# A change to a kernel

A Trainium2 kernel in raw Bass. Each change is traced through the code before it is run; then its result is given, and at the end why.

## The inputs

From the reference program:

~~~python
kernel_name = 'mk_adaln_d2_jaxref_r8_1eb60a'
~~~

The reference program's inputs, by name, type and shape:

~~~text
L0_attn_x: float32 [1, 2048, 128]
L0_attn_Wq: float32 [128, 128]
L0_attn_Wk: float32 [128, 128]
L0_attn_Wv: float32 [128, 128]
L0_attn_Wo: float32 [128, 128]
L0_attn_Wbet: float32 [128, 16]
L0_attn_Wf: float32 [128, 16]
L0_attn_norm_w: float32 [128]
L0_ffn_qw: float32 [128, 128]
L0_ffn_qb: float32 [128]
L0_ffn_kw: float32 [128, 32]
L0_ffn_kb: float32 [32]
L0_ffn_vw: float32 [128, 32]
L0_ffn_vb: float32 [32]
L0_ffn_ow: float32 [128, 128]
L0_ffn_ob: float32 [128]
L0_ffn_gate_w: float32 [128, 8]
L0_ffn_w1: float32 [8, 128, 256]
L0_ffn_w2: float32 [8, 256, 128]
L0_ffn_norm1_w: float32 [128]
L0_ffn_norm2_w: float32 [128]
L0_c: float32 [1, 128]
L0_wmod: float32 [128, 768]
L1_attn_Wq: float32 [8, 128, 128]
L1_attn_bq: float32 [8, 128]
L1_attn_Wk: float32 [8, 128, 128]
L1_attn_bk: float32 [8, 128]
L1_attn_Wv: float32 [8, 128, 128]
L1_attn_bv: float32 [8, 128]
L1_attn_Wo: float32 [8, 128, 128]
L1_attn_bo: float32 [8, 128]
L1_attn_ln1_s: float32 [8, 128]
L1_attn_ln1_b: float32 [8, 128]
L1_attn_Wf1: float32 [8, 128, 512]
L1_attn_bf1: float32 [8, 512]
L1_attn_Wf2: float32 [8, 512, 128]
L1_attn_bf2: float32 [8, 128]
L1_attn_ln2_s: float32 [8, 128]
L1_attn_ln2_b: float32 [8, 128]
L1_ffn_gate_w: float32 [8, 128]
L1_ffn_w1: float32 [8, 128, 352]
L1_ffn_w2: float32 [8, 352, 128]
L1_ffn_w3: float32 [8, 128, 352]
L1_c: float32 [1, 128]
L1_wmod: float32 [128, 768]
~~~

## The kernel

This version passes the check below. Parts that the changes do not touch are left out, as marked.

~~~python
import math
import struct
from contextlib import ExitStack
import concourse.bass as bass
from concourse import mybir
F32 = mybir.dt.float32
BF16 = mybir.dt.bfloat16
I32 = mybir.dt.int32
ALU = mybir.AluOpType
ACT = mybir.ActivationFunctionType
AX = mybir.AxisListType
P = 128
T = 2048
D = 128
NT = T // P
CH = 512
NC = T // CH
TPC = CH // P
# ... lines 19 to 22 left out
NB, FB = 8, 512
# ... lines 24 to 34 left out
def build(nc, A, out):
    ctx = ExitStack()
    with ctx:
# ... lines 38 to 41 left out
        PS = ctx.enter_context(nc.psum_tensor("PS", [P, 8, CH], F32))
# ... lines 43 to 46 left out
        HT = sb("HT", [P, T])
        ident = sb("ident", [P, P])
# ... lines 49 to 59 left out
        lnz1 = sb("lnz1", [P, 1])
# ... lines 61 to 70 left out
        def norm_set(tag, **kw):
            s = {n: sem(f"s_{n}{tag}") for n in ("stat", "rstd", "normed", "normg", "turned", "feat", "tok") if n not in kw}
# ... lines 73 to 80 left out
        def ts_(c):
            return slice(TPC * c, TPC * c + TPC)
        def cs(c):
            return slice(CH * c, CH * c + CH)
        def norm_stats(v, chain, S_, src, c, eps, rms):
            for t in tiles(c):
                last = v.bn_stats(st[:, t, :], src[:, t, :])
# ... lines 88 to 97 left out
        def norm_rstd(g, chain, S_, k, c, rms):
# ... lines 99 to 102 left out
            g.tensor_tensor(nb[:, a], nm1[:, a], rs[:, a], ALU.mult).then_inc(S_["rstd"], 1)
        def norm_pow(g, S_, k, c):
            g.wait_ge(S_["stat"], upto(k, c))
            g.tensor_tensor(rs[:, ts_(c)], vh[:, ts_(c)], mhalf[:, ts_(c)], ALU.pow).then_inc(S_["rstd"], 1)
        def v_norm_apply(v, S_, src, k, c):
            v.wait_ge(S_["rstd"], upto(k, c))
            for t in tiles(c):
                last = v.tensor_scalar(XN[:, t, :], src[:, t, :], ag[:, t, 0:1], rs[:, t:t + 1], ALU.subtract, ALU.mult)
            last.then_inc(S_["normed"], 1)
        def norm_apply(a, S_, src, k, c):
            a.wait_ge(S_["rstd"], upto(k, c))
            for t in tiles(c):
                last = a.activation(XN[:, t, :], src[:, t, :], ACT.Identity, scale=rs[:, t:t + 1],
                                    bias=nb[:, t:t + 1])
            last.then_inc(S_["normed"], 1)
        def norm_turn(pe, S_, k, c, free=None):
# ... lines 119 to 122 left out
            for j, t in enumerate(tiles(c)):
                last = pe.transpose(PS[:, 7, P * j:P * j + P], XN[:, t, :], ident[:, :])
            last.then_inc(S_["turned"], 1)
        def norm_feat(a, S_, k, c, scale, bias):
            a.wait_ge(S_["turned"], upto(k, c))
            return a.activation(HT[:, cs(c)], PS[:, 7, :], ACT.Identity, scale=scale, bias=bias).then_inc(S_["feat"], 1)
        def norm_tok(v, chain, S_, k, c, scale, bias):
            v.wait_ge(S_["normg"], upto(k, c))
            a = ts_(c)
            m = v.tensor_tensor(H[:, a, :], XN[:, a, :], scale.unsqueeze(1).to_broadcast([P, TPC, D]), ALU.mult)
            if bias is not None:
                chain.link(m)
                m = v.tensor_tensor(H[:, a, :], H[:, a, :], bias.unsqueeze(1).to_broadcast([P, TPC, D]), ALU.add)
# ... lines 136 to 196 left out
        def heads(x):
            return slice(HH * x, HH * x + HH)
# ... lines 199 to 216 left out
        def g_pre(g, chain):
            chain.link(g.memset(ident[:, :], 0.0))
# ... lines 219 to 221 left out
            g.memset(lnz1[:, :], -0.5 * math.log(1e-6))
            g.memset(mhalf[:, :], -0.5)
            chain.link(g.memset(eps1[:, :], 1e-6))
            g.affine_select(out=ident[:, :], in_=ident[:, :], compare_op=ALU.not_equal, fill=1.0,
# ... lines 226 to 241 left out
        def pe_turn_x(pe, c):
# ... lines 243 to 246 left out
            for j, t in enumerate(tiles(c)):
                last = pe.transpose(PS[:, 6 + c % 2, P * j:P * j + P], XN[:, t, :], ident[:, :])
            last.then_inc(SM["turned"], 1)
        def pe_qkv(pe, c):
            pe.wait_ge(s_w0, 7 * 16)
            pe.wait_ge(SM["feat"], c + 1)
            for s in tiles(c):
# ... lines 254 to 256 left out
                pe.matmul(PS[:, s % 4, 0:NQ + D], HT[:, P * s:P * s + P], WC[:, :], start=True, stop=True).then_inc(s_amm, 1)
# ... lines 258 to 269 left out
        def act_feat_x(a, c):
            a.wait_ge(SM["turned"], c + 1)
            a.wait_ge(s_modv, 1)
            a.activation(HT[:, cs(c)], PS[:, 6 + c % 2, :], ACT.Identity, scale=modc[:, 0, 1:2], bias=modc[:, 0, 0:1]).then_inc(SM["feat"], 1)
# ... lines 274 to 408 left out
        def act_state(a):
            for s in range(NT):
                for x in range(2):
                    a.wait_ge(s_state, hx(s, x))
                    for h in range(HH * x, HH * x + HH):
                        n = 2 * D + H0 + h
                        last = a.activation(AS[:, :, h, :], SS[s % 2][:, :, h, :], ACT.Copy, scale=SG[:, s, n:n + 1])
# ... lines 416 to 433 left out
        def pe_w(pe, s, x):
            pe.wait_ge(s_pr, hx(s, x))
            for i in range(HD):
                pe.matmul(PS[:, x, 0:HH * SCOL], ident[:, :], PR[:, i, heads(x), :].rearrange("p h c -> p (h c)"), start=i == 0, stop=False,
                          skip_group_check=True)
            pe.matmul(PS[:, x, 0:HH * SCOL].rearrange("p (h c) -> p h c", h=HH)[:, :, 0:HD], ident[:, :],
                      V0[:, s, HH * HD * x:HH * HD * (x + 1)].rearrange("p (h c) -> p h c", h=HH),
                      start=False, stop=True, skip_group_check=True).then_inc(s_w, 1)
        def pe_o(pe, s, x):
# ... lines 443 to 445 left out
            for i in range(HD):
                last = pe.matmul(PS[:, 2 + s % 2, HH * SCOL * x:HH * SCOL * (x + 1)], ident[:, :],
# ... lines 448 to 458 left out
        def pe_spread(pe, k):
# ... lines 460 to 464 left out
            for n in range(4):
# ... lines 466 to 472 left out
                last = pe.transpose(PS[:, 4 + k % 4, P * n:P * n + P], m, ident[:, :])
            last.then_inc(s_rt, 1)
        def pe_chain(pe):
# ... lines 476 to 484 left out
            for j in range(HD):
                last = pe.transpose(PS[:, j // 4, P * (j % 4):P * (j % 4) + P], SH[:, :, j], ident[:, :])
# ... lines 487 to 495 left out
        def act_spread(a, k):
            a.wait_ge(s_rt, k + 1)
            a.wait_ge(s_qs, hx(NT - 2, 1))
            a.activation(big[:, CH * k:CH * k + CH], PS[:, 4 + k % 4, :], ACT.Copy).then_inc(s_ra, 1)
# ... lines 500 to 512 left out
        def v_chain(v, chain):
# ... lines 514 to 516 left out
            for k in range(0, NR, 2):
# ... lines 518 to 522 left out
                v.tensor_copy(big[:, CH * k:CH * k + CH], PS[:, 4 + k % 4, :]).then_inc(s_rv, 1)
# ... lines 524 to 536 left out
        def pe_corr(pe, s):
# ... lines 538 to 540 left out
            pe.matmul(o, ident[:, :], O[:, s, :, 0:HD], start=True, stop=False, skip_group_check=True)
            pe.wait_ge(s_cp, s + 1)
            for j in range(n):
                last = pe.matmul(o, ident[:, :], CP[s % 3][:, j, :, :].rearrange("p h c -> p (h c)"), start=False, stop=j == n - 1,
                                 skip_group_check=True)
            last.then_inc(s_cs, 1)
        def pe_turn_o(pe, c):
# ... lines 548 to 550 left out
            for j, t in enumerate(tiles(c)):
                last = pe.transpose(PS[:, c % 2, P * j:P * j + P], Y[:, t, :], ident[:, :])
            last.then_inc(s_ot, 1)
        def pe_proj_o(pe, c):
# ... lines 555 to 557 left out
            for j, t in enumerate(tiles(c)):
                last = pe.matmul(PS[:, 2 + c % 2, P * j:P * j + P], HT[:, P * t:P * t + P], Wo0[:, :], start=True, stop=True)
# ... lines 560 to 573 left out
        def act_rt(a, c):
            a.wait_ge(s_on2, c + 1)
            g = slice(TPC * H0 * c, TPC * H0 * (c + 1))
            a.activation(kn2[:, g], kn2[:, g], ACT.Sqrt).then_inc(s_osq, 1)
        def act_ht(a, c):
            a.wait_ge(s_ot, c + 1)
            a.activation(HT[:, cs(c)], PS[:, c % 2, :], ACT.Copy).then_inc(s_otc, 1)
# ... lines 581 to 605 left out
        def v_sums(v, chain, c):
            v.wait_ge(s_sq, c + 1)
            g = slice(TPC * H0 * c, TPC * H0 * (c + 1))
            chain.link(v.tensor_reduce(kn2[:, g], KN[:, ts_(c), :].rearrange("p s (h i) -> p (s h) i", i=HD), AX.X, ALU.add))
            v.tensor_scalar(kn2[:, g], kn2[:, g], 1.0 / HD, 1e-6, ALU.mult, ALU.add).then_inc(s_on2, 1)
        def v_scale(v, chain, c):
            v.wait_ge(s_osq, c + 1)
            g = slice(TPC * H0 * c, TPC * H0 * (c + 1))
# ... lines 614 to 659 left out
        KP = tmpb[:, 3 * T:3 * T + 3 * CH].rearrange("p (a n) -> p a n", a=3)
        PB = tmpb[:, 0:4 * T].bitcast(F32).rearrange("p (b j n) -> p b j n", b=2, j=REP)
        AO = tmpb[:, 4 * T:6 * T].bitcast(F32).rearrange("p (s d) -> p s d", s=NT)
        PV = sb("PV", [P, CH], F32, b0)
# ... lines 664 to 735 left out
        def sp_rest(sp, u):
            if u == 0:
                sp.wait_ge(s_const2, 2)
                k_rows(sp, slice(1, NKV), s_stack_rest)
            if u == 1:
                q_rows(sp, slice(2, 4), s_stack_rest)
            if u == 2:
                sp.wait_ge(s_stack_rest, STACKED)
                q_rows(sp, slice(4, PAIRS), s_stack_rest)
# ... lines 745 to 748 left out
        def g_sel(g, chain):
            g.memset(SELQ[:, :, :, :], 0.0)
            chain.link(g.memset(SELK[:, :, :], 0.0))
            for c in range(NC):
                last = g.tensor_copy(kf[32 * c:32 * c + 32, :], ident[32 * c:32 * c + 32, 32 * c:32 * c + HD])
            chain.link(last)
            for n, (a, b) in enumerate(TERMS):
                g.tensor_copy(SELQ[:, a, :, :].rearrange("r j (x n i) -> r j x n i", x=2, n=HD)[:, :, :, n, :],
                              ident[0:32, 0:32].rearrange("r (j x i) -> r j x i", j=2, x=2))
# ... lines 758 to 761 left out
        def v_kones(v, chain):
            v.wait_ge(s_const, 1)
            k2 = kones[:, 1:3]
            chain.link(v.tensor_reduce(k2, ident[:, :].rearrange("p (x q) -> p x q", x=2)[:, :, SK:SK + HD], AX.X, ALU.add))
            chain.link(v.tensor_reduce(kones[:, 0:1], k2, AX.X, ALU.add))
            v.sem_inc(s_kone, 1)
        def g_gqa_pre(g, chain):
            chain.link(g.memset(VS[:, :, :, :], 0.0))
            g.tensor_copy(identb[:, :], ident[:, :]).then_inc(s_const2, 1)
# ... lines 771 to 783 left out
        def pe_turn_q(pe, c):
# ... lines 785 to 788 left out
            for j, t in enumerate(tiles(c)):
                last = pe.transpose(PS[:, 7 - 2 * (c % 2), P * j:P * j + P], XN[:, t, :], ident[:, :])
            last.then_inc(SM["turned"], 1)
        def pe_proj_k(pe, c):
            pe.matmul(PS[32 * c:32 * c + 32, 4, :], gw["kw"][:, :], HT[:, cs(c)], start=True, stop=True,
                      tile_position=(0, 32 * c)).then_inc(s_b0k, 1)
        def pe_proj_q(pe, c):
            if c >= 2:
                pe.wait_ge(s_q32, c - 1)
            pe.matmul(PS[:, c % 2, :], gw["qw"][:, :], HT[:, cs(c)], start=True, stop=True).then_inc(s_b0q, 1)
        def pe_proj_v(pe, c):
            for t in tiles(c):
                last = pe.matmul(PS[:, 6, 32 * t:32 * t + 32], HT[:, P * t:P * t + P], gw["vw"][:, :], start=True, stop=True)
# ... lines 802 to 823 left out
        def act_stack(a, n):
            what, c, jj = STK[n]
            a.wait_ge(s_stk, n + 1)
            if what == "q":
                a.activation(QST[:, jj, cs(c)], PS[:, 2 + n % 2, :], ACT.Identity, bias=zero1[:, 0:1]).then_inc(s_stkc, 1)
            else:
                a.activation(KST[:, 0, cs(c)], PS[:, 2 + n % 2, :], ACT.Identity, bias=kones[:, 0:1]).then_inc(s_stkc, 1)
# ... lines 831 to 852 left out
        def act_q32(a, c):
            a.wait_ge(s_b0q, c + 1)
            a.activation(yq[:, cs(c)], PS[:, c % 2, :], ACT.Identity, bias=gw["qb"][:, 0:1]).then_inc(s_q32, 1)
        def act_gqa_pre(a):
# ... lines 857 to 859 left out
            for c in range(NC):
                a.wait_ge(SM["turned"], upto(1, c))
                a.activation(HT[:, cs(c)], PS[:, 7 - 2 * (c % 2), :], ACT.Identity, scale=modc[:, 0, 4:5],
                             bias=modc[:, 0, 3:4]).then_inc(SM["feat"], 1)
# ... lines 864 to 868 left out
            a.activation(PV[:, :], PS[:, 4, :], ACT.Identity, bias=gw["kb"][:, 0:1]).then_inc(s_k32, 1)
# ... lines 870 to 893 left out
        def v_split(v, chain, x, q, done, n):
            v.tensor_copy(q(0), x).then_inc(done, 1)
            v.wait_ge(done, n + 1)
            chain.link(v.tensor_tensor(x, x, q(0), ALU.subtract))
            v.tensor_copy(q(1), x).then_inc(done, 1)
            v.wait_ge(done, n + 2)
            v.tensor_tensor(q(2), x, q(1), ALU.subtract).then_inc(done, 1)
# ... lines 901 to 916 left out
        def pe_job(pe, job):
# ... lines 918 to 925 left out
            if what == "max":
# ... lines 927 to 931 left out
                for x in range(2):
                    r = slice(64 * x, 64 * x + SK)
                    pe.matmul(PS[:, b + x, :], QST[r, 2 * g + jj, CH * qc + P * t:CH * qc + P * t + P], KST[r, g, cs(kc)],
# ... lines 935 to 938 left out
            elif what == "turn_ao":
                pe.wait_ge(s_ao, NU - NC + u + 1)
                for j, t in enumerate(tiles(u)):
                    m = pe.transpose(PS[:, b, P * j:P * j + P], AO[:, t, :], ident[:, :])
# ... lines 943 to 948 left out
            elif what == "turn_n":
                pe.wait_ge(SM["normed"], upto(2, u))
                pe.sem_inc(SM["normg"], 1)
                for j, t in enumerate(tiles(u)):
                    m = pe.transpose(PS[:, b, P * j:P * j + P], XN[:, t, :], ident[:, :])
                m.then_inc(s_mjob, 2)
                pe.sem_inc(SM["turned"], 1)
            elif what == "logits":
                pe.wait_ge(R0["s_in"], 16)
                pe.wait_ge(SM["feat"], upto(2, u))
                for j, t in enumerate(tiles(u)):
                    m = pe.matmul(PS[:, b, E0 * j:E0 * j + E0], HT[:, P * t:P * t + P], gate0[:, :], start=True, stop=True)
                m.then_inc(s_mjob, 2)
            else:
                for t in range(TPC):
                    m = pe.transpose(PS[:, b, P * t:P * t + P], PV[:, P * t:P * t + P], ident[:, :])
                m.then_inc(s_mjob, 2)
        def v_job(v, chain, job):
# ... lines 967 to 992 left out
            elif what == "ow":
# ... lines 994 to 1000 left out
                if u != 0:
                    for c in ((0, 1) if u == 1 else (u,)):
                        v.wait_ge(SM["rstd"], upto(2, c))
                        v.tensor_tensor(XN[:, ts_(c), :], Y[:, ts_(c), :], rs[:, ts_(c)].unsqueeze(2).to_broadcast([P, TPC, D]),
                                        ALU.mult).then_inc(SM["normed"], 1)
            elif what == "turn_n":
                v.tensor_scalar(HT[:, cs(u)], PS[:, b, :], gw["n1c"][:, 0:1], None, ALU.mult).then_inc(SM["feat"], 1)
# ... lines 1008 to 1042 left out
        def pe_values(pe, u, kt, half):
# ... lines 1044 to 1047 left out
            h = slice(CH // 2 * half, CH // 2 * (half + 1))
# ... lines 1049 to 1054 left out
        def pe_gqa(pe):
# ... lines 1056 to 1064 left out
            for u in range(NU):
                g, qc = u // NC, u % NC
                pe.wait_ge(s_row[u % 2], ROWS * (u // 2 + 1))
                for i in range(UM):
# ... lines 1069 to 1072 left out
                    for x in range(2):
                        r = slice(64 * x, 64 * x + SR)
# ... lines 1075 to 1093 left out
        def act_gqa(a):
            for u in range(NU):
                for kt in range(NT):
# ... lines 1097 to 1100 left out
                    for j in range(REP):
                        at = UI * u + REP * kt + j
                        a.wait_ge(s_qk, at + 1)
                        a.activation(PB[:, kt % 2, j, :], PS[:, at % 3, :], ACT.Exp, scale=HD ** -0.5).then_inc(s_exp, 1)
# ... lines 1105 to 1116 left out
        def router(tag, stack, E, nth):
# ... lines 1118 to 1122 left out
            r["scr"] = nc.dram_tensor(f"scr_w{tag}", (NT, E, P), F32).ap()
# ... lines 1124 to 1129 left out
        def v_top2(v, chain, r):
            L, t, m, k = r["L"], r["t"], r["m"], r["k"]
            for n, one in enumerate(("one", "two")):
                src = L
                if n:
                    chain.link(v.tensor_scalar(r["u"][:, :, :], r["one"][:, :, :], -1e30, None, ALU.mult))
                    chain.link(v.tensor_tensor(r["u"][:, :, :], r["u"][:, :, :], L[:, :, :], ALU.add))
                    src = r["u"]
                chain.link(v.tensor_reduce(m[:, :], src[:, :, :], AX.X, ALU.max))
                chain.link(v.tensor_tensor(t[:, :, :], src[:, :, :], bc(m[:, :]), ALU.is_equal))
# ... lines 1140 to 1142 left out
        def pe_weights(pe, r):
            pe.wait_ge(r["s_w"], r["nth"])
            pe.transpose(PS[:, 5, 0:P], r["wt"][:, :, :].rearrange("p s e -> p (s e)"), ident[:, :]).then_inc(r["s_tr"], 1)
# ... lines 1146 to 1161 left out
        HID = sb("HID", [P, 4, CH], F32, c0)
# ... lines 1163 to 1205 left out
        def pe_route0(pe, r):
            pe.wait_ge(r["s_cnt"], 1)
            pe.matmul(PS[:, 6, 0:8], below[:, :], r["two"][:, 0, :], start=True, stop=True).then_inc(r["s_cntd"], 1)
            for _ in range(3):
                pe.matmul(PS[:, 7, :], ident[:, :], HT[:, cs(0)], start=True, stop=True)
# ... lines 1211 to 1217 left out
        def sp_row(sp, r, e, k):
            src = r["scr"].rearrange("s e p -> e s p")
            src = src[e] if isinstance(e, int) else src[bass.ds(e, 1), :, :].rearrange("e s p -> (e s) p")
            sp.dma_start(SB[:, k, :, :], src.partition_broadcast(P)).then_inc(s_sb0[k], 16)
# ... lines 1222 to 1234 left out
        def pe_sums0(pe):
            for c in range(NC):
                pe.matmul(PS[:, c, :], ident[:, :], HT[:, cs(c)], start=True, stop=False, skip_group_check=True)
            pe.sem_inc(s_hfree, 4)
        def pe_row(pe, r):
            pe.wait_ge(r["s_pd"], r["nth"])
            for c in range(NC):
                for j, t in enumerate(tiles(c)):
                    last = pe.matmul(PS[:, 4 + c, P * j:P * j + P], ident[:, E0 * t:E0 * t + 1].to_broadcast([P, P]), r["wtT"][:, :],
# ... lines 1244 to 1258 left out
        def pe_pair0(pe, out_at):
            for i in range(2 * IT + 3):
                if i < 2 * IT:
# ... lines 1262 to 1266 left out
                    pe.matmul(PS[:, 4 + i % 4, :], W1[:, k, P * m:P * m + P], HT[:, cs(c)], start=True, stop=True).then_inc(s_h, 1)
# ... lines 1268 to 1280 left out
        def pe_back0(pe, c):
            pe.wait_ge(s_oc, c + 1)
            for j, t in enumerate(tiles(c)):
                last = pe.transpose(PS[:, BACK0[c], P * j:P * j + P], OT[:, P * t:P * t + P], ident[:, :])
# ... lines 1285 to 1343 left out
                                    ALU.mult).then_inc(s_hid, 1)
                for s in s_sb0:
                    v.sem_inc(s, -16)
                v.sem_inc(s_g, -2 * IT)
        def pe_back(pe, OT):
            for c in range(NC):
                pe.wait_ge(s_oc, NC + c + 1)
                for j, t in enumerate(tiles(c)):
                    last = pe.transpose(PS[:, 4 + c, P * j:P * j + P], OT[:, P * t:P * t + P], ident[:, :])
                last.then_inc(s_ott, 1)
        def act_back(a, OT, hfree, scale):
            a.wait_ge(hfree, 4)
            for c in range(NC):
                a.activation(OT[:, cs(c)], PS[:, c, :], ACT.Identity, scale=scale).then_inc(s_oc, 1)
        c0.close()
        d0 = ExitStack()
        G2B = sb("G2B", [P, CH], F32, d0)
        Y1, Y2 = sb("Y1", [P, CH], F32, d0), sb("Y2", [P, CH], F32, d0)
        N1, N2 = sb("N1", [P, TPC, D], F32, d0), sb("N2", [P, TPC, D], F32, d0)
        BS = sb("BS", [P, 2, TPC, 6], F32, d0)
        BA = sb("BA", [P, 2, TPC, 2], F32, d0)
        VE = sb("VE", [P, 2, TPC], F32, d0)
        RR = sb("RR", [P, 2, TPC], F32, d0)
        X1 = sb("X1", [P, 2, CH], F32, d0)
        HF = sb("HF", [P, KF, CH], F32, d0)
        EK, RK = sb("EK", [P, NC, CH], F32, d0), sb("RK", [P, NC, CH], F32, d0)
        Q1 = sb("Q1", [P, T], F32, d0)
        ZR = sb("ZR", [P, NC, CH], F32, d0)
        acc = sb("acc", [P, 2, 3], F32, d0)
        KS = sb("KS", [P, 2], F32, d0)
        KR, KG = sb("KR", [P, 1], F32, d0), sb("KG", [P, 1], F32, d0)
        GB = sb("GB", [P, 1], F32, d0)
        WO2 = sb("WO2", [P, D], F32, d0)
        s_lw = [sem(f"s_lw{k}") for k in range(2)]
        s_k, s_v, s_q = sem("s_k"), sem("s_v"), sem("s_q")
        s_kr, s_ks, s_qe = sem("s_kr"), sem("s_ks"), sem("s_qe")
        s_p, s_vv = sem("s_p"), sem("s_vv")
        s_wb, s_bm, s_bo = sem("s_wb"), sem("s_bm"), sem("s_bo")
        s_wo, s_g1, s_y1, s_t1, s_ep1 = sem("s_wo"), sem("s_g1"), sem("s_y1"), sem("s_t1"), sem("s_ep1")
        s_r1, s_n1, s_u1, s_bx1 = sem("s_r1"), sem("s_n1"), sem("s_u1"), sem("s_bx1")
        s_f1, s_hf, s_f2, s_g2 = sem("s_f1"), sem("s_hf"), sem("s_f2"), sem("s_g2")
        s_y2, s_t2, s_ep2, s_r2 = sem("s_y2"), sem("s_t2"), sem("s_ep2"), sem("s_r2")
        s_n2, s_u2, s_bx2, s_ga = sem("s_n2"), sem("s_u2"), sem("s_bx2"), sem("s_ga")
# ... lines 1387 to 1395 stand in the diff
                sp.dma_start(WA[:, k, j, :], A["L1_attn_" + w][b]).then_inc(s_lw[k], 16)
            sp.dma_start(WF1[:, k, :], A["L1_attn_Wf1"][b]).then_inc(s_lw[k], 16)
            sp.dma_start(WF2[:, k, :, :], A["L1_attn_Wf2"][b].rearrange("(m f) d -> f m d", f=P)).then_inc(s_lw[k], 16)
            for j, w in enumerate(COLS):
                sp.dma_start(CL[:, k, j:j + 1], A["L1_attn_" + w][b].rearrange("(p a) -> p a", a=1)).then_inc(s_lw[k], 16)
            for m in range(KF):
                sp.dma_start(CL[:, k, BF1 + m:BF1 + m + 1],
                             A["L1_attn_bf1"][b, P * m:P * m + P].rearrange("(p a) -> p a", a=1)).then_inc(s_lw[k], 16)
        def sp_blocks(sp):
            for e in range(E1):
                sp.dma_start(gate1[:, e:e + 1], A["L1_ffn_gate_w"][e].rearrange("(p a) -> p a", a=1)).then_inc(R1["s_in"], 16)
            for b in range(2, NB):
                sp.wait_ge(s_bx2, NC * (b - 1))
                sp_block(sp, b)
        def col(b, j):
            return CL[:, b % 2, j:j + 1]
        def pe_in(pe, b, j, c, bank, done, *free):
            pe.wait_ge(*((s_bx2, NC * (b - 1) + c + 1) if b else (S4["feat"], c + 1)))
            for f in free:
                pe.wait_ge(*f)
            pe.matmul(PS[:, bank, :], WA[:, b % 2, j, :], HT[:, cs(c)], start=True, stop=True).then_inc(done, 1)
        KBANK, VBANK, QBANK, OBANK = (1, 3, 4, 3), (5, 1, 2, 6), (0, 2, 0, 4), (7, 5, 3, 4)
        def pe_k(pe, b, c, *free):
            pe_in(pe, b, 0, c, KBANK[c], s_k, *free)
        def pe_v(pe, b, c, *free):
            pe_in(pe, b, 1, c, VBANK[c], s_v, *free)
# ... lines 1422 to 1443 stand in the diff
            if n:
                pe.wait_ge(s_bx2, n)
            pe_turn(pe, 7, flat(N2), s_u2)
        def pe_f1(pe, b, m):
            n = NC * b + m
            pe.wait_ge(s_bx1, n + 1)
            for j in range(KF):
                if j >= 2:
                    pe.wait_ge(s_hf, KF * n + j - 1)
                pe.matmul(PS[:, 3 + j % 2, :], WF1[:, b % 2, P * j:P * j + P], X1[:, n % 2, :], start=True, stop=True).then_inc(s_f1, 1)
        def pe_f2(pe, b, m, js):
            n = NC * b + m
            for j in js:
                pe.wait_ge(s_hf, KF * n + j + 1)
                f = pe.matmul(PS[:, 5, :], WF2[:, b % 2, j, :], HF[:, j, :], start=(j == 0), stop=(j == KF - 1))
            if js[-1] == KF - 1:
                f.then_inc(s_f2, 1)
        def pe_body(pe, b):
            n = NC * b
            pe.wait_ge(s_wb, b + 1)
# ... lines 1464 to 1476 stand in the diff
                    pe_f2(pe, b, m, range(KF))
                    pe_u1(pe, n + m + 1)
                    if m:
                        pe_u2(pe, n + m - 1)
                    if m + 2 < NC:
                        pe_t1(pe, n + m + 2)
                    elif b < NB - 1:
                        pe.wait_ge(s_lw[(b + 1) % 2], LW * ((b + 1) // 2 + 1))
                        pe_q(pe, b + 1, 0)
                else:
                    if b == NB - 1:
                        pe_out1(pe, 0)
                    pe_f2(pe, b, m, range(KF // 2))
                    pe_u2(pe, n + m - 1)
                    pe_f2(pe, b, m, range(KF // 2, KF))
                    if b < NB - 1:
                        pe_k(pe, b + 1, 0)
                    else:
                        pe_out1(pe, 1)
                pe_t2(pe, n + m)
            if b < NB - 1:
                pe_inputs(pe, b + 1)
            else:
                pe_turn1(pe, 0)
                pe_out1(pe, 2)
                pe_logits1(pe, 0)
                pe_turn1(pe, 1)
                pe_u2(pe, n + NC - 1)
                pe_logits1(pe, 1)
                pe_out1(pe, 3)
                pe_turn1(pe, 2)
                pe_logits1(pe, 2)
                pe_turn1(pe, 3)
                pe_logits1(pe, 3)
        def pe_out1(pe, c):
            pe.wait_ge(s_bx2, NC * (NB - 1) + c + 1)
            if c == 3:
                pe.wait_ge(s_x3, 1)
            for j in range(TPC):
                x = pe.transpose(PS[:, c % 3, P * j:P * j + P], HT[:, CH * c + P * j:CH * c + P * j + P], ident[:, :])
            x.then_inc(s_bxt, 1)
        def pe_turn1(pe, c):
            pe.wait_ge(SM["normed"], upto(5, c))
            if c >= 2:
                pe.wait_ge(SM["feat"], upto(5, c - 2))
            for j, t in enumerate(tiles(c)):
                x = pe.transpose(PS[:, 3 + c % 2, P * j:P * j + P], XN[:, t, :], ident[:, :])
            x.then_inc(SM["turned"], 1)
        def pe_logits1(pe, c):
            pe.wait_ge(R1["s_in"], 16 + 16 * E1)
            pe.wait_ge(SM["feat"], upto(5, c))
            for t in tiles(c):
                x = pe.matmul(PS[:, 5, E1 * t:E1 * t + E1], HT[:, P * t:P * t + P], gate1[:, :], start=True, stop=True)
            if c == NC - 1:
                x.then_inc(R1["s_mm"], 1)
        def pe_inputs(pe, b):
            n = NC * b
            if b == 0:
                norm_turn(pe, S4, 4, 1, (S4["feat"], 1))
            pe_q(pe, b, 1)
            pe_k(pe, b, 1)
# ... lines 1538 to 1544 stand in the diff
            if b == 0:
                norm_turn(pe, S4, 4, 3, (S4["feat"], 3))
            pe_v(pe, b, 1, (s_kr, n + 1))
            pe_k(pe, b, 3, (s_kr, n + 3))
            pe_q(pe, b, 3, (s_kr, n + 3))
            pe_v(pe, b, 2, (s_qe, n + 2))
            pe_v(pe, b, 3)
            for _ in range(WARM):
                pe.matmul(PS[:, 7, :], WA[:, b % 2, 0, :], HT[:, cs(0)], start=True, stop=True)
        def pe_blocks(pe):
            pe.wait_ge(s_lw[0], LW)
            norm_turn(pe, S4, 4, 0)
            pe_q(pe, 0, 0)
            pe_k(pe, 0, 0)
            pe_inputs(pe, 0)
            for b in range(NB):
                pe_body(pe, b)
        KGROUPS = (slice(0, 1), slice(1, 3), slice(3, 4))
        def act_k(a, b, g):
            c = KGROUPS[g]
            n = c.stop - c.start
            x = PS[:, KBANK[c.start]:KBANK[c.start] + n, :]
            a.wait_ge(s_k, NC * b + c.stop)
            a.activation(EK[:, c, :], x, ACT.Exp, bias=col(b, BK))
            a.activation(RK[:, c, :], x, ACT.Relu, bias=col(b, BK)).then_inc(s_kr, n)
        def act_qe(a, b, c):
            a.wait_ge(s_q, NC * b + c + 1)
            return a.activation(Q1[:, cs(c)], PS[:, QBANK[c], :], ACT.Exp, bias=col(b, BQ))
        def act_qr(a, b, c):
            a.wait_ge(s_q, NC * b + c + 1)
            return a.activation(ZR[:, c, :], PS[:, QBANK[c], :], ACT.Relu, bias=col(b, BQ))
        def act_x2(a, b, c):
            n = NC * b + c
            a.wait_ge(s_u2, n + 1)
            if b == NB - 1:
                a.wait_ge(s_ga, 1)
            a.activation(HT[:, cs(c)], PS[:, 7, :], ACT.Identity, scale=col(b, C2), bias=col(b, B2)).then_inc(s_bx2, 1)
        def act_inputs(a, chain, b):
            n = NC * b
            a.preload_act_table_set("natural_log_exp_and_others")
            if b == 0:
                act_feat4(a, 0)
                act_qr(a, b, 0)
            act_qe(a, b, 0).then_inc(s_qe, 1)
            act_k(a, b, 0)
            if b == 0:
                act_feat4(a, 1)
            act_qe(a, b, 1)
            act_qr(a, b, 1).then_inc(s_qe, 1)
            if b == 0:
                act_feat4(a, 2)
            act_k(a, b, 1)
            if b:
                act_x2(a, b - 1, NC - 1)
            act_qe(a, b, 2)
            if b == 0:
                act_feat4(a, 3)
            act_k(a, b, 2)
            act_qr(a, b, 2).then_inc(s_qe, 1)
            act_qe(a, b, 3)
            act_qr(a, b, 3).then_inc(s_qe, 1)
            a.wait_ge(s_ks, b + 1)
            for h in range(2):
                a.wait_ge(s_p, n + 2 * h + 2)
                c = slice(2 * CH * h, 2 * CH * h + 2 * CH)
                last = a.activation(Q1[:, c], Q1[:, c], ACT.Ln, scale=KS[:, 1:2], bias=tiny1[:, 0:1])
            chain.link(last)
            a.preload_act_table_set("gelu_apprx_tanh_and_others")
# ... lines 1613 to 1628 stand in the diff
            act_v(a, b, 1)
            act_g1(a, b, 0)
            act_v(a, b, 2)
            act_g1(a, b, 1)
            act_v(a, b, 3)
            act_g1(a, b, 2)
            act_g1(a, b, 3)
            act_x1(a, b, 0)
            for m in range(NC):
                n = NC * b + m
                for j in range(KF):
                    a.wait_ge(s_f1, KF * n + j + 1)
                    a.activation(HF[:, j, :], PS[:, 3 + j % 2, :], ACT.Gelu_apprx_tanh, bias=col(b, BF1 + j)).then_inc(s_hf, 1)
                if m == NC - 1:
                    act_x2(a, b, m - 1)
                    if b < NB - 1:
# ... lines 1645 to 1652 stand in the diff
                        act_x2(a, b, m - 1)
        def act_blocks(a, chain):
            act_inputs(a, chain, 0)
            for b in range(NB):
                act_body(a, b)
                if b < NB - 1:
                    act_inputs(a, chain, b + 1)
                else:
                    act_feat1(a, 0)
                    act_feat1(a, 1)
                    act_x2(a, b, NC - 1)
                    act_feat1(a, 2)
                    act_feat1(a, 3)
        def act_feat1(a, c):
            a.wait_ge(SM["turned"], upto(5, c))
            a.activation(HT[:, cs(c)], PS[:, 3 + c % 2, :], ACT.Identity, scale=modc[:, 1, 4:5], bias=modc[:, 1, 3:4]).then_inc(SM["feat"], 1)
        def v_k(v, chain, b, g):
            c = KGROUPS[g]
            v.wait_ge(s_kr, NC * b + c.stop)
            chain.link(v.scalar_tensor_tensor(out=RK[:, c, :], in0=EK[:, c, :], scalar=1.0, in1=RK[:, c, :],
                                              op0=ALU.min, op1=ALU.add, accum_out=acc[:, 1, g:g + 1]))
        def v_kv(v, b, g):
            c = KGROUPS[g]
            v.wait_ge(s_v, NC * b + c.stop)
            return v.scalar_tensor_tensor(out=EK[:, c, :], in0=PS[:, VBANK[c.start]:VBANK[c.start] + c.stop - c.start, :],
                                          scalar=col(b, BV), in1=RK[:, c, :],
                                          op0=ALU.add, op1=ALU.mult, accum_out=acc[:, 0, g:g + 1])
        def v_p(v, chain, b, c):
            v.wait_ge(s_qe, NC * b + c + 1)
            chain.link(v.tensor_scalar(Q1[:, cs(c)], Q1[:, cs(c)], -1.0, 1.0, ALU.add, ALU.add))
            v.scalar_tensor_tensor(out=Q1[:, cs(c)], in0=ZR[:, c, :], scalar=1.0, in1=Q1[:, cs(c)],
                                   op0=ALU.add, op1=ALU.min).then_inc(s_p, 1)
# ... lines 1685 to 1694 stand in the diff
            v_kv(v, b, 0)
            v_k(v, chain, b, 2)
            v.tensor_reduce(KS[:, 1:2], acc[:, 1, :], AX.X, ALU.add).then_inc(s_ks, 1)
            v_p(v, chain, b, 2)
            v_p(v, chain, b, 3)
            v.wait_ge(s_ks, b + 1)
            chain.link(v.tensor_scalar(KR[:, :], KS[:, 1:2], 1e-30, None, ALU.max))
            v.reciprocal(KR[:, :], KR[:, :])
            for g in (1, 2):
                kv = v_kv(v, b, g)
            chain.link(kv)
            chain.link(v.tensor_reduce(KS[:, 0:1], acc[:, 0, :], AX.X, ALU.add))
            chain.link(v.tensor_scalar(KG[:, :], KS[:, 0:1], KR[:, 0:1], 0.5, ALU.mult, ALU.mult))
            v.tensor_scalar(WO2[:, :], WA[:, b % 2, 3, :], KG[:, 0:1], None, ALU.mult).then_inc(s_wb, 1)
            v.wait_ge(s_bm, b + 1)
# ... lines 1710 to 1763 stand in the diff
            for b in range(NB):
                if b == NB - 1:
                    v.wait_ge(s_lw[b % 2], LW * (b // 2 + 1))
                    v.tensor_scalar(CL[:, b % 2, C2:B2 + 1], CL[:, b % 2, C2:B2 + 1], modc[:, 1, 2:3], None, ALU.mult).then_inc(s_ga, 1)
                v_body(v, chain, b)
                if b < NB - 1:
# ... lines 1770 to 1778 stand in the diff
                    v_stat1(v, chain, 3)
                    v_norm_apply(v, SM, X, 5, 2)
                    v_norm_apply(v, SM, X, 5, 3)
        def v_out1(v, chain, c):
            v.wait_ge(s_bxt, c + 1)
            chain.link(v.tensor_tensor(X[:, ts_(c), :], X[:, ts_(c), :], PS[:, c % 3, :].rearrange("p (t d) -> p t d", t=TPC), ALU.add))
            v.sem_inc(s_x3, 1)
        def v_stat1(v, chain, c):
            norm_stats(v, chain, SM, X, c, 1e-5, False)
        def g_blocks(g):
            def g1(n):
                g.wait_ge(s_ep1, n + 1)
                g.tensor_tensor(RR[:, 0, :], VE[:, 0, :], mhalf[:, 0:TPC], ALU.pow).then_inc(s_r1, 1)
            def g2(n):
                g.wait_ge(s_ep2, n + 1)
                g.tensor_tensor(RR[:, 1, :], VE[:, 1, :], mhalf[:, 0:TPC], ALU.pow).then_inc(s_r2, 1)
            for b in range(NB):
                n = NC * b
                g1(n)
                for m in range(NC):
                    if m + 1 < NC:
                        g1(n + m + 1)
                    if m:
                        g2(n + m - 1)
                if b == NB - 1:
                    norm_pow(g, SM, 5, 0)
                    norm_pow(g, SM, 5, 1)
                g2(n + NC - 1)
            norm_pow(g, SM, 5, 2)
            norm_pow(g, SM, 5, 3)
        d0.close()
        e0 = ExitStack()
        R1 = router("1", e0, E1, 2)
        HTILES = [(m, min(P, F1 - m)) for m in range(0, F1, P)]
        M1 = len(HTILES)
        IT1 = NC * M1
        G1 = sb("G1", [P, 2, F1], F32, e0)
        G3 = sb("G3", [P, 2, F1], F32, e0)
        G2 = sb("G2", [P, 2, M1, D], F32, e0)
        SB1 = sb("SB1", [P, 2, NT, P], F32, e0)
        XS = sb("XS", [P, 2, CH], F32, e0)
        HG = sb("HG", [P, 4, CH], F32, e0)
        OT1 = sb("OT1", [P, T], F32, e0)
        zero = sb("zero", [P, CH], F32, e0)
# ... lines 1823 to 1852 left out
        def sp_row1(sp, e, k):
            src = R1["scr"].rearrange("s e p -> e s p")[bass.ds(e, 1), :, :].rearrange("e s p -> (e s) p")
            sp.dma_start(SB1[:, k, :, :], src.partition_broadcast(P)).then_inc(s_sb0[k], 16)
# ... lines 1856 to 1868 left out
        def g_moe1(g, chain):
            with g.Fori(0, E1 // 2):
                n = chain.n
                for k in range(2):
                    g.wait_ge(s_sb0[k], 16)
                    for c in range(NC):
                        i = NC * k + c
                        g.wait_ge(s_xsfree, i + 1)
                        chain.link(g.tensor_tensor(XS[:, c % 2, :], HT[:, cs(c)],
# ... lines 1878 to 1884 left out
        def pe_sums1(pe):
            pe.wait_ge(s_zero, 1)
            for c in range(NC):
                pe.matmul(PS[:, c, :], ident[:, :], zero[:, :], start=True, stop=False, skip_group_check=True)
# ... lines 1889 to 1963 left out
        def _(g):
# ... lines 1965 to 1974 left out
            g.wait_ge(SM["rstd"], 2 * NC)
# ... lines 1976 to 1984 left out
            for c in range(NC):
                g.wait_ge(s_sq3, c + 1)
                if c == 0:
                    g.sem_inc(SM["rstd"], NC)
# ... lines 1989 to 2018 left out
        def _(pe):
# ... lines 2020 to 2029 left out
            pe.sem_inc(SM["turned"], NC)
# ... lines 2031 to 2082 left out
~~~

## The check

Each version is built for the chip and then run in the instruction-level simulator with its race detector on. The run must end, and the outputs must be finite and agree with the reference within bounds. A version can fail by a data race, a semaphore race, a deadlock, NaN or inf, wrong values, a read of memory that it has not written, or a refusal by the build. The simulator fills memory that was never written with NaN and refuses most reads of bytes that still belong to an earlier tile.

## Change 1, to the kernel above

~~~diff
--- before.py
+++ after.py
@@ -1387,9 +1387,16 @@
         s_bxt, s_x3 = sem("s_bxt"), sem("s_x3")
         COLS = ("bq", "bk", "bv", "ln1_s", "ln1_b", "ln2_s", "ln2_b", "bo", "bf2")
         BQ, BK, BV, C1, B1, C2, B2, BO, BF2, BF1 = range(10)
-        WARM = 6
+        WARM = 4
+        HC, OBANK0B = CH // 2, 6
         LW = (4 + 2 + len(COLS) + KF) * 16
         EPS_Z = 1e-6
+        def upto1(n):
+            return n + n // NC + 2
+        def counts(side):
+            return upto2 if side else upto1
+        def upto2(n):
+            return n + (n + 1) // NC + 1
         def sp_block(sp, b):
             k = b % 2
             for j, w in enumerate(("Wk", "Wv", "Wq", "Wo")):
@@ -1422,22 +1429,45 @@
         def pe_q(pe, b, c, *free):
             pe_in(pe, b, 2, c, QBANK[c], s_q, *free)
         def pe_wo(pe, b, c):
-            pe.wait_ge(s_vv, NC * b + c + 1)
+            if c == 0:
+                pe.wait_ge(s_vv, upto1(NC * b) - 1)
+                pe.matmul(PS[:, OBANK[0], 0:HC], WO2[:, :], Q1[:, 0:HC], start=True, stop=True).then_inc(s_wo, 1)
+                pe.wait_ge(s_vv, upto1(NC * b))
+                pe.matmul(PS[:, OBANK0B, 0:HC], WO2[:, :], Q1[:, HC:CH], start=True, stop=True).then_inc(s_wo, 1)
+                return
+            pe.wait_ge(s_vv, upto1(NC * b + c))
             pe.matmul(PS[:, OBANK[c], :], WO2[:, :], Q1[:, cs(c)], start=True, stop=True).then_inc(s_wo, 1)
         def pe_turn(pe, bank, src, done):
             for j in range(TPC):
                 x = pe.transpose(PS[:, bank, P * j:P * j + P], src[:, P * j:P * j + P], ident[:, :])
             x.then_inc(done, 1)
+        def pe_turn_halves(pe, banks, src, ready, count, done):
+            pe.wait_ge(ready, count - 1)
+            for j in range(TPC):
+                if j == TPC // 2:
+                    x.then_inc(done, 1)
+                    pe.wait_ge(ready, count)
+                x = pe.transpose(PS[:, banks[2 * j // TPC], P * j:P * j + P], src[:, P * j:P * j + P], ident[:, :])
+            x.then_inc(done, 1)
         def flat(N):
             return N[:, :, :].rearrange("p t d -> p (t d)")
         def pe_t1(pe, n):
-            pe.wait_ge(s_y1, n + 1)
+            if n % NC == 0:
+                pe_turn_halves(pe, (1, 0), Y1, s_y1, upto1(n), s_t1)
+                return
+            pe.wait_ge(s_y1, upto1(n))
             pe_turn(pe, 1, Y1, s_t1)
         def pe_u1(pe, n):
-            pe.wait_ge(s_n1, n + 1)
+            if n % NC == 0:
+                pe_turn_halves(pe, (2, 6), flat(N1), s_n1, upto1(n), s_u1)
+                return
+            pe.wait_ge(s_n1, upto1(n))
             pe_turn(pe, 2, flat(N1), s_u1)
         def pe_t2(pe, n):
-            pe.wait_ge(s_y2, n + 1)
+            if n % NC == NC - 1:
+                pe_turn_halves(pe, (6, 7), Y2, s_y2, upto2(n), s_t2)
+                return
+            pe.wait_ge(s_y2, upto2(n))
             pe_turn(pe, 6, Y2, s_t2)
         def pe_u2(pe, n):
             pe.wait_ge(s_n2, n + 1)
@@ -1464,13 +1494,13 @@
             pe.wait_ge(s_qe, n + NC)
             pe.matmul(PS[:, 0, 0:1], WO2[:, :], oneP[:, :], start=True, stop=True).then_inc(s_bm, 1)
             pe_wo(pe, b, 0)
+            pe_t1(pe, n)
             pe_wo(pe, b, 1)
-            pe_t1(pe, n)
             pe_wo(pe, b, 2)
             pe_wo(pe, b, 3)
             pe_u1(pe, n)
             pe_t1(pe, n + 1)
-            pe.wait_ge(s_g1, n + NC)
+            pe.wait_ge(s_g1, upto1(n + NC - 1))
             for m in range(NC):
                 pe_f1(pe, b, m)
                 if m < NC - 1:
@@ -1538,7 +1568,7 @@
             if b == 0:
                 norm_turn(pe, S4, 4, 2, (S4["feat"], 2))
             pe_k(pe, b, 2)
-            pe_v(pe, b, 0, *([(s_g2, n)] if b else []))
+            pe_v(pe, b, 0, *([(s_g2, upto2(n - 1))] if b else []))
             pe_q(pe, b, 2, (s_qe, n + 1))
             if b:
                 pe_u2(pe, n - 1)
@@ -1613,16 +1643,35 @@
         def act_feat4(a, c):
             norm_feat(a, S4, 4, c, modc[:, 1, 1:2], modc[:, 1, 0:1])
         def act_v(a, b, c):
+            if c == 0:
+                a.activation(Q1[:, 0:HC], Q1[:, 0:HC], ACT.Tanh, scale=0.5, bias=lnz1[:, 0:1]).then_inc(s_vv, 1)
+                a.activation(Q1[:, HC:CH], Q1[:, HC:CH], ACT.Tanh, scale=0.5, bias=lnz1[:, 0:1]).then_inc(s_vv, 1)
+                return
             a.activation(Q1[:, cs(c)], Q1[:, cs(c)], ACT.Tanh, scale=0.5, bias=lnz1[:, 0:1]).then_inc(s_vv, 1)
         def act_g1(a, b, c):
-            a.wait_ge(s_wo, NC * b + c + 1)
+            if c == 0:
+                a.wait_ge(s_wo, upto1(NC * b) - 1)
+                a.wait_ge(s_bo, b + 1)
+                a.activation(ZR[:, 0, 0:HC], PS[:, OBANK[0], 0:HC], ACT.Gelu_apprx_tanh, bias=GB[:, 0:1]).then_inc(s_g1, 1)
+                a.wait_ge(s_wo, upto1(NC * b))
+                a.activation(ZR[:, 0, HC:CH], PS[:, OBANK0B, 0:HC], ACT.Gelu_apprx_tanh, bias=GB[:, 0:1]).then_inc(s_g1, 1)
+                return
+            a.wait_ge(s_wo, upto1(NC * b + c))
             a.wait_ge(s_bo, b + 1)
             a.activation(ZR[:, c, :], PS[:, OBANK[c], :], ACT.Gelu_apprx_tanh, bias=GB[:, 0:1]).then_inc(s_g1, 1)
         def act_x1(a, b, c):
             n = NC * b + c
-            a.wait_ge(s_u1, n + 1)
+            if c == 0:
+                if n >= 2:
+                    a.wait_ge(s_y2, upto2(n - 1 - 1))
+                a.wait_ge(s_u1, upto1(NC * b) - 1)
+                a.activation(X1[:, n % 2, 0:HC], PS[:, 2, 0:HC], ACT.Identity, scale=col(b, C1), bias=col(b, B1))
+                a.wait_ge(s_u1, upto1(n))
+                a.activation(X1[:, n % 2, HC:CH], PS[:, 6, HC:CH], ACT.Identity, scale=col(b, C1), bias=col(b, B1)).then_inc(s_bx1, 1)
+                return
+            a.wait_ge(s_u1, upto1(n))
             if n >= 2:
-                a.wait_ge(s_y2, n - 1)
+                a.wait_ge(s_y2, upto2(n - 1 - 1))
             a.activation(X1[:, n % 2, :], PS[:, 2, :], ACT.Identity, scale=col(b, C1), bias=col(b, B1)).then_inc(s_bx1, 1)
         def act_body(a, b):
             act_v(a, b, 0)
@@ -1645,8 +1694,12 @@
                         act_qr(a, b + 1, 0)
                 a.wait_ge(s_f2, n + 1)
                 if n:
-                    a.wait_ge(s_y2, n)
-                a.activation(G2B[:, :], PS[:, 5, :], ACT.Gelu_apprx_tanh, bias=col(b, BF2)).then_inc(s_g2, 1)
+                    a.wait_ge(s_y2, upto2(n - 1))
+                if m == NC - 1:
+                    a.activation(G2B[:, 0:HC], PS[:, 5, 0:HC], ACT.Gelu_apprx_tanh, bias=col(b, BF2)).then_inc(s_g2, 1)
+                    a.activation(G2B[:, HC:CH], PS[:, 5, HC:CH], ACT.Gelu_apprx_tanh, bias=col(b, BF2)).then_inc(s_g2, 1)
+                else:
+                    a.activation(G2B[:, :], PS[:, 5, :], ACT.Gelu_apprx_tanh, bias=col(b, BF2)).then_inc(s_g2, 1)
                 if m < NC - 1:
                     act_x1(a, b, m + 1)
                     if m:
@@ -1685,10 +1738,10 @@
         def v_inputs(v, chain, b):
             n = NC * b
             if b:
-                v_stats(v, chain, 1, 6, s_t2, s_ep2, n - 1)
+                v_stats(v, chain, 1, (6, 7), s_t2, s_ep2, n - 1, True)
             v_p(v, chain, b, 0)
             if b:
-                v_apply(v, 1, 6, N2, s_r2, s_u2, s_n2, n - 1)
+                v_apply(v, 1, (6, 7), N2, s_r2, s_u2, s_n2, n - 1)
             v_k(v, chain, b, 0)
             v_p(v, chain, b, 1)
             v_k(v, chain, b, 1)
@@ -1710,54 +1763,73 @@
             v.tensor_scalar(GB[:, :], PS[:, 0, 0:1], col(b, BO), None, ALU.add).then_inc(s_bo, 1)
         def v_y1(v, b, c):
             n = NC * b + c
-            v.wait_ge(s_g1, n + 1)
+            if c == 0:
+                if n:
+                    v.wait_ge(s_t1, upto1(n - 1))
+                v.wait_ge(s_g1, upto1(NC * b) - 1)
+                v.tensor_tensor(Y1[:, 0:HC], ZR[:, 0, 0:HC], HT[:, 0:HC], ALU.add).then_inc(s_y1, 1)
+                v.wait_ge(s_g1, upto1(n))
+                v.tensor_tensor(Y1[:, HC:CH], ZR[:, 0, HC:CH], HT[:, HC:CH], ALU.add).then_inc(s_y1, 1)
+                return
+            v.wait_ge(s_g1, upto1(n))
             if n:
-                v.wait_ge(s_t1, n)
+                v.wait_ge(s_t1, upto1(n - 1))
             v.tensor_tensor(Y1[:, :], ZR[:, c, :], HT[:, cs(c)], ALU.add).then_inc(s_y1, 1)
-        def v_stats(v, chain, side, bank, turned, done, n):
-            v.wait_ge(turned, n + 1)
+        def v_stats(v, chain, side, banks, turned, done, n, halves=False):
+            v.wait_ge(turned, counts(side)(n) - (1 if halves else 0))
             for j in range(TPC):
-                x = v.bn_stats(BS[:, side, j, :], PS[:, bank, P * j:P * j + P])
+                if halves and j == TPC // 2:
+                    v.wait_ge(turned, counts(side)(n))
+                x = v.bn_stats(BS[:, side, j, :], PS[:, banks[2 * j // TPC], P * j:P * j + P])
             chain.link(x)
             for j in range(TPC):
                 x = v.bn_aggr(BA[:, side, j, :], BS[:, side, j, :])
             chain.link(x)
             v.tensor_scalar(VE[:, side, :], BA[:, side, :, 1], 1e-6, None, ALU.add).then_inc(done, 1)
-        def v_apply(v, side, bank, N, rstd, used, done, n):
+        def v_apply(v, side, banks, N, rstd, used, done, n, halves=False):
             v.wait_ge(rstd, n + 1)
             if n:
-                v.wait_ge(used, n)
+                v.wait_ge(used, n if side else upto1(n - 1))
             for j in range(TPC):
-                x = v.tensor_scalar(N[:, j, :], PS[:, bank, P * j:P * j + P], BA[:, side, j, 0:1], RR[:, side, j:j + 1],
+                x = v.tensor_scalar(N[:, j, :], PS[:, banks[2 * j // TPC], P * j:P * j + P], BA[:, side, j, 0:1], RR[:, side, j:j + 1],
                                     ALU.subtract, ALU.mult)
+                if halves and j == TPC // 2 - 1:
+                    x.then_inc(done, 1)
             x.then_inc(done, 1)
         def v_first(v, chain, n):
-            v_stats(v, chain, 0, 1, s_t1, s_ep1, n)
+            v_stats(v, chain, 0, (1, 0) if n % NC == 0 else (1, 1), s_t1, s_ep1, n, n % NC == 0)
         def v_body(v, chain, b):
             n = NC * b
             v_y1(v, b, 0)
             v_first(v, chain, n)
             v_y1(v, b, 1)
-            v_apply(v, 0, 1, N1, s_r1, s_u1, s_n1, n)
+            v_apply(v, 0, (1, 0), N1, s_r1, s_u1, s_n1, n, True)
             for m in range(NC):
                 if m + 1 < NC:
                     v_first(v, chain, n + m + 1)
                 if m:
-                    v_stats(v, chain, 1, 6, s_t2, s_ep2, n + m - 1)
+                    v_stats(v, chain, 1, (6, 6), s_t2, s_ep2, n + m - 1)
                 if m + 2 < NC:
                     v_y1(v, b, m + 2)
                 if m + 1 < NC:
-                    v_apply(v, 0, 1, N1, s_r1, s_u1, s_n1, n + m + 1)
+                    v_apply(v, 0, (1, 1), N1, s_r1, s_u1, s_n1, n + m + 1)
                 if m:
-                    v_apply(v, 1, 6, N2, s_r2, s_u2, s_n2, n + m - 1)
+                    v_apply(v, 1, (6, 6), N2, s_r2, s_u2, s_n2, n + m - 1)
                 if b == NB - 1 and m == NC - 1:
                     v_out1(v, chain, 0)
                     v_stat1(v, chain, 0)
                     v_out1(v, chain, 1)
                     v_norm_apply(v, SM, X, 5, 0)
-                v.wait_ge(s_g2, n + m + 1)
                 if n + m:
-                    v.wait_ge(s_t2, n + m)
+                    v.wait_ge(s_t2, upto2(n + m - 1))
+                if m == NC - 1:
+                    k = (n + m) % 2
+                    v.wait_ge(s_g2, upto2(NC * b + NC - 1) - 1)
+                    v.tensor_tensor(Y2[:, 0:HC], G2B[:, 0:HC], X1[:, k, 0:HC], ALU.add).then_inc(s_y2, 1)
+                    v.wait_ge(s_g2, upto2(n + m))
+                    v.tensor_tensor(Y2[:, HC:CH], G2B[:, HC:CH], X1[:, k, HC:CH], ALU.add).then_inc(s_y2, 1)
+                    continue
+                v.wait_ge(s_g2, upto2(n + m))
                 v.tensor_tensor(Y2[:, :], G2B[:, :], X1[:, (n + m) % 2, :], ALU.add).then_inc(s_y2, 1)
         def v_blocks(v, chain):
             v_inputs(v, chain, 0)
@@ -1770,9 +1842,9 @@
                     v_inputs(v, chain, b + 1)
                 else:
                     v_stat1(v, chain, 1)
-                    v_stats(v, chain, 1, 6, s_t2, s_ep2, NC * NB - 1)
+                    v_stats(v, chain, 1, (6, 7), s_t2, s_ep2, NC * NB - 1, True)
                     v_norm_apply(v, SM, X, 5, 1)
-                    v_apply(v, 1, 6, N2, s_r2, s_u2, s_n2, NC * NB - 1)
+                    v_apply(v, 1, (6, 7), N2, s_r2, s_u2, s_n2, NC * NB - 1)
                     v_out1(v, chain, 2)
                     v_stat1(v, chain, 2)
                     v_out1(v, chain, 3)
~~~

### Trace

1. The hunks, in order.
- Constants: WARM 6 to 4; new HC=256, OBANK0B=6; `upto1`, `upto2`, `counts`.
- PE helpers: `pe_wo` chunk 0 split over banks 7 and 6; `pe_turn_halves`; `pe_t1` halves in banks 1,0; `pe_u1` halves in 2,6; `pe_t2` halves of the last tile in 6,7.
- `pe_body`: `pe_t1(pe, n)` moved before `pe_wo(pe, b, 1)`; the s_g1 count changes.
- `pe_inputs`: s_g2 count.
- ACT: `act_v`, `act_g1` and `act_x1` split for c=0 (Q1, ZR, X1); G2B split at m=3.
- VectorE: `v_y1` halves, `v_stats`/`v_apply` with bank pairs, Y2 halves at m=3, and the last calls in `v_inputs` and `v_blocks`.

2. Counts. `upto1(4b+c)` = 5b+c+2. With two increments for chunk 0 and one for each other chunk, block b starts at 5b, has 5b+1 after the first half, 5b+2 after the second, and 5b+5 after c=3. So `upto1(n)-1` at c=0 is the first half and `upto1(n-1)` at n=4b is 5b, the whole previous block. First trips: n=0 gives 1 and 2; n=3 gives 5; n=4 gives 6 and 7; n=31 gives 40.
`upto2(4b+c)` is 5b+c+1 for c<3 and 5b+5 for c=3, whose first half is 5b+4. n=2 gives 3, n=3 gives 4 then 5, n=4 gives 6, n=31 gives 39 then 40.

3. Do the increments match? s_vv, s_wo, s_g1, s_y1, s_t1 and s_u1 each get two at c=0. s_n1 gets its extra one from `if halves and j == TPC // 2 - 1`, and `v_apply` is called with True only for n%4==0. s_y2, s_t2 and s_g2 get two at c=3. s_n2 and s_u2 stay one per tile, as `used, n if side else upto1(n - 1)` keeps. s_ep1, s_r1, s_ep2 and s_r2 are untouched, and g_blocks still counts n+1. Each changed semaphore has one incrementing engine, so no two engines can meet the same intermediate value.

4. `pe_wo` chunk 0: could bank 6 still be read? The latest earlier users are VBANK[3]=6 and the previous block's t2. `v_kv(v, b, g)` for g=2 reads bank 6 and is chained ahead of the WO2 write that raises s_wb, which `pe_body` awaits. N2's `v_apply` ends in s_n2, which `pe_u2(pe, n-1)` awaits in the inputs. Bank 7 last fed `act_x2(b-1,3)`; `pe_k(b,3)` waits s_bx2 to 4b, that very increment. Both halves are free. ACT reads bank 7 while PE writes bank 6, different banks.

5. Moved `pe_t1`: does PE wait for something behind it? At b=0, t1 wants s_y1>=1, from `v_y1`, from s_g1>=1, from `act_g1`, which needs s_wo>=1 and s_bo>=1. s_wo 1 and 2 are issued before t1; s_bo comes from GB, which needs s_bm, issued earlier still. ACT order is act_v(0), act_v(1), act_g1(0), none needing wo(1). VectorE runs y1(0), stats(n), then y1(1), which needs wo(1), after t1 in PE order. No cycle.

6. t1's second half writes bank 0, columns 256 to 511. Could `PS[:, 0, 0:1]` still be under read for GB? s_y1 comes after s_g1, after s_bo, after that read. QBANK[2]=0 was read before s_qe reached n+4, awaited at the top. The next write of bank 0 is `pe_q(b+1,0)` at m=2, well after `pe_u1(n)` waited for both s_n1 increments. While bank 0 is written, bn_stats reads only bank 1. The next t1(n+1) into bank 1 stands after that same u1 wait. Safe.

7. u1's second half in bank 6: does `act_g1` still read columns 0 to 255 there? s_n1 follows rstd, both t1 halves, both s_y1, and s_g1 at 5b+2, which is raised by that reader. Closed. `act_x1` reads `PS[:, 6, HC:CH]` after s_u1 at 5b+2; the columns written are P*2 to P*4, 256 to 511, the same ones. Bank 6 is next written by t2(n), which waits s_y2, from s_g2, f2, f1, s_bx1, and s_bx1 is raised by the second half of x1. The first half has no increment, but it precedes the second on ACT, a strict FIFO per the Trainium skill's TensorE page, and act_k relies on a final increment in the same form.

8. Last tile: t2's second half writes bank 7. Does `act_x2(b,2)` still read it? ACT runs `act_x2(a, b, m - 1)` at m=3 before both G2B halves; the second t2 half waits s_y2=5b+5, which follows s_g2=5b+5. So it is past. The first half, into bank 6, waits 5b+4, and VectorE runs N2's `v_apply` for n+2 before writing Y2. `pe_u2(n+3)` rewrites bank 7 only after s_n2, raised after v_apply's last bank 7 read. Between them in the last block, PE writes banks 3, 4, 2 and 5 only.

9. SBUF. Y1: `v_y1` at n=4 waits s_t1>=5, so old transposes are done; halves are disjoint columns. G2B: ACT waits s_y2 at `upto2(n-1)`, so the old data has been consumed; each half has its own s_g2 count. Y2 waits s_t2 at `upto2(n+m-1)`; at n+m=4 that is 5. X1 at c=0, n=4 waits s_y2>=3, tile 2's read of the same slot. N1 at n=4 waits s_u1>=5. ZR: `act_g1` still waits s_bo, which follows v_p's reads. Q1 halves follow Ln through `chain.link(last)` in `act_inputs`, and PE waits s_vv 5b+1 and 5b+2 separately.

10. Remaining counts. `pe_v(b,0)` into bank 5 waits s_g2 at 5b, both G2B reads. `pe.wait_ge(s_g1, upto1(n + NC - 1))` is 5b+5, so banks 3 and 4 are free before f1. `continue` at m=3 skips only the common Y2 write. Last-block logits in bank 5 wait on feat, which ACT raises after G2B. The shorter WARM loop carries no semaphore.

11. Operand legality: PE writes fp32 PSUM from SBUF, each split matmul stays in one bank, and its start=True clears bits where nothing accumulates. VectorE's stats take one PSUM input. `counts` names `upto2` before its definition but calls it later. Whether HC is used in omitted lines cannot be seen.

12. No fault emerges. The riskiest new access is the second u1 half, sharing bank 6 with the second half of `act_g1`; it is closed by `v.wait_ge(s_g1, upto1(n))` in `v_y1`, upstream of s_n1. The forecast is a pass.

Verdict before the run: it passes the check (chance of passing: 88 in 100).

### Result

The version passed the check. It also gave the right result on a Trainium2 chip.

## Why change 1 passed

A near version failed with a data race:

~~~text
PsumBankConflict: PSUM bank conflict (core 0): Activation READ(PS) and the earlier PE WRITE(PS) both use PSUM bank 7, partitions 0-31, and nothing orders them: the earlier instruction is PE instruction #5331 and engine Activation is only synchronized with PE instructions through #5330.
Prior Instruction I-12534 :  PE Matmult wait:S[s_vv]>=2 out=[dt.float32@PS_set+3840:[[4096, 128], [1, 256]]] in=[dt.float32@Q1_set+256:[[2048, 128], [1, 256]], dt.float32@WO2_set:[[128, 128], [1, 128]]] start_tensor_calc=True stop_tensor_calc=True tile_size=(128, 128) tile_position=(0, 0)  update:S[s_wo]++1
[cut]
~~~

From that version to this one (the hunks that bear on the fault; 7 others are left out):

~~~diff
--- before.py
+++ after.py
@@ -1389,5 +1389,5 @@
         BQ, BK, BV, C1, B1, C2, B2, BO, BF2, BF1 = range(10)
         WARM = 4
-        HC = CH // 2
+        HC, OBANK0B = CH // 2, 6
         LW = (4 + 2 + len(COLS) + KF) * 16
         EPS_Z = 1e-6
@@ -1434,5 +1434,5 @@
                 pe.matmul(PS[:, OBANK[0], 0:HC], WO2[:, :], Q1[:, 0:HC], start=True, stop=True).then_inc(s_wo, 1)
                 pe.wait_ge(s_vv, upto1(NC * b))
-                pe.matmul(PS[:, OBANK[0], HC:CH], WO2[:, :], Q1[:, HC:CH], start=True, stop=True).then_inc(s_wo, 1)
+                pe.matmul(PS[:, OBANK0B, 0:HC], WO2[:, :], Q1[:, HC:CH], start=True, stop=True).then_inc(s_wo, 1)
                 return
             pe.wait_ge(s_vv, upto1(NC * b + c))
@@ -1442,5 +1442,5 @@
                 x = pe.transpose(PS[:, bank, P * j:P * j + P], src[:, P * j:P * j + P], ident[:, :])
             x.then_inc(done, 1)
-        def pe_turn_halves(pe, bank, src, ready, count, done):
+        def pe_turn_halves(pe, banks, src, ready, count, done):
             pe.wait_ge(ready, count - 1)
             for j in range(TPC):
@@ -1448,5 +1448,5 @@
                     x.then_inc(done, 1)
                     pe.wait_ge(ready, count)
-                x = pe.transpose(PS[:, bank, P * j:P * j + P], src[:, P * j:P * j + P], ident[:, :])
+                x = pe.transpose(PS[:, banks[2 * j // TPC], P * j:P * j + P], src[:, P * j:P * j + P], ident[:, :])
             x.then_inc(done, 1)
         def flat(N):
@@ -1454,5 +1454,5 @@
         def pe_t1(pe, n):
             if n % NC == 0:
-                pe_turn_halves(pe, 1, Y1, s_y1, upto1(n), s_t1)
+                pe_turn_halves(pe, (1, 0), Y1, s_y1, upto1(n), s_t1)
                 return
             pe.wait_ge(s_y1, upto1(n))
@@ -1460,5 +1460,5 @@
         def pe_u1(pe, n):
             if n % NC == 0:
-                pe_turn_halves(pe, 2, flat(N1), s_n1, upto1(n), s_u1)
+                pe_turn_halves(pe, (2, 6), flat(N1), s_n1, upto1(n), s_u1)
                 return
             pe.wait_ge(s_n1, upto1(n))
@@ -1466,14 +1466,10 @@
         def pe_t2(pe, n):
             if n % NC == NC - 1:
-                pe_turn_halves(pe, 6, Y2, s_y2, upto2(n), s_t2)
+                pe_turn_halves(pe, (6, 7), Y2, s_y2, upto2(n), s_t2)
                 return
             pe.wait_ge(s_y2, upto2(n))
             pe_turn(pe, 6, Y2, s_t2)
         def pe_u2(pe, n):
-            if n % NC == NC - 1:
-                pe.wait_ge(s_bx2, n)
-                pe_turn_halves(pe, 7, flat(N2), s_n2, upto2(n), s_u2)
-                return
-            pe.wait_ge(s_n2, upto2(n))
+            pe.wait_ge(s_n2, n + 1)
             if n:
                 pe.wait_ge(s_bx2, n)
@@ -1667,5 +1655,5 @@
                 a.activation(ZR[:, 0, 0:HC], PS[:, OBANK[0], 0:HC], ACT.Gelu_apprx_tanh, bias=GB[:, 0:1]).then_inc(s_g1, 1)
                 a.wait_ge(s_wo, upto1(NC * b))
-                a.activation(ZR[:, 0, HC:CH], PS[:, OBANK[0], HC:CH], ACT.Gelu_apprx_tanh, bias=GB[:, 0:1]).then_inc(s_g1, 1)
+                a.activation(ZR[:, 0, HC:CH], PS[:, OBANK0B, 0:HC], ACT.Gelu_apprx_tanh, bias=GB[:, 0:1]).then_inc(s_g1, 1)
                 return
             a.wait_ge(s_wo, upto1(NC * b + c))
@@ -1680,5 +1668,5 @@
                 a.activation(X1[:, n % 2, 0:HC], PS[:, 2, 0:HC], ACT.Identity, scale=col(b, C1), bias=col(b, B1))
                 a.wait_ge(s_u1, upto1(n))
-                a.activation(X1[:, n % 2, HC:CH], PS[:, 2, HC:CH], ACT.Identity, scale=col(b, C1), bias=col(b, B1)).then_inc(s_bx1, 1)
+                a.activation(X1[:, n % 2, HC:CH], PS[:, 6, HC:CH], ACT.Identity, scale=col(b, C1), bias=col(b, B1)).then_inc(s_bx1, 1)
                 return
             a.wait_ge(s_u1, upto1(n))
~~~

The split of chunk 0 lets one engine read a first half while PE is still writing the second, so the two halves must not share a PSUM bank. The line that keeps this right is `pe.matmul(PS[:, OBANK0B, 0:HC], WO2[:, :], Q1[:, HC:CH], start=True, stop=True).then_inc(s_wo, 1)`, with `OBANK0B` = 6 while `OBANK[0]` = 7.

In the near version that matmul wrote `PS[:, OBANK[0], HC:CH]`. Its message names PE's write at `PS_set+3840` (7·512+256, bank 7, columns 256 to 511), waiting `S[s_vv]>=2`, against an Activation read of bank 7 that is ordered only through the previous PE instruction. The reader is likely the first-half Gelu of `act_g1`, which waits only `upto1(NC * b) - 1`. The columns are disjoint, but the message and the Trainium skill's PSUM page both count by bank and 32-partition quadrant, not by address.

The same rule is met by the pairs (1, 0), (2, 6) and (6, 7) in the transposes. Bank 6 is reused by the second u1 half only after `act_g1`'s read of it, through `v.wait_ge(s_g1, upto1(n))`, s_y1, s_t1, s_ep1, s_r1 and s_n1.

The trace in hindsight. The forecast was right. Step 4 decided it, with "ACT reads bank 7 while PE writes bank 6, different banks"; step 6 carried the idea to banks 1 and 0, while steps 7 and 8 checked the other users of banks 6 and 7, not a read of the first half during the write of the second. Step 4 gave this half a line and did not state the bank rule behind it; step 12 called bank 6's later reuse the riskiest access, while the near version failed at the `act_g1` pair. No step's conclusion is false, but step 6 names `pe_q(b+1,0)` as the next write of bank 0 for every block; in the last block it is `pe_out1(pe, 0)` at m=3, also after `pe_u1(n)`. The result settles the moved `pe_t1` of step 5 and the semaphore counts of steps 2 and 3. Step 11 left open whether `HC` is used in omitted lines; the pass shows no harm from it.

To carry over. When a PSUM result is split so that its first half is read while PE writes the second, check that the halves lie in different banks, since disjoint columns of one bank on the same partitions still conflict; then check that the borrowed bank's earlier reader is ordered before each new write.
